# A change to a kernel

A Trainium2 kernel in raw Bass. Each change is traced through the code before it is run; then its result is given, and at the end why.

## The inputs

From the reference program:

~~~python
kernel_name = 'mk_prb_d2_jaxref_r8_4bf721'
~~~

The reference program's inputs, by name, type and shape:

~~~text
L0_attn_x: float32 [2, 1024, 512]
L0_attn_Wqkv: float32 [512, 384]
L0_attn_bqkv: float32 [384]
L0_attn_Wo: float32 [128, 512]
L0_attn_bo: float32 [512]
L0_ffn_W_res: float32 [16, 512]
L0_ffn_W_pre: float32 [4, 512]
L0_ffn_W_post: float32 [4, 512]
L0_ffn_H_res_base: float32 [4, 4]
L0_ffn_H_pre_base: float32 [4]
L0_ffn_H_post_base: float32 [4]
L0_ffn_gate: float32 [1]
L0_ffn_W_branch: float32 [128, 128]
L1_attn_Wq: float32 [4096, 512]
L1_attn_Wk_down: float32 [256, 512]
L1_attn_Wv_down: float32 [256, 512]
L1_attn_Wk_up: float32 [1024, 256]
L1_attn_Wv_up: float32 [1024, 256]
L1_attn_Wo: float32 [512, 4096]
L1_ffn_weight: float32 [512, 512]
L1_ffn_lora_A: float32 [8, 512, 16]
L1_ffn_lora_B: float32 [8, 16, 512]
L1_ffn_gw1: float32 [32, 512]
L1_ffn_gb1: float32 [32]
L1_ffn_ln_gamma: float32 [32]
L1_ffn_ln_beta: float32 [32]
L1_ffn_gw2: float32 [8, 32]
L1_ffn_gb2: float32 [8]
~~~

## The kernel

This version passes the check below. Parts that the changes do not touch are left out, as marked.

~~~python
from contextlib import ExitStack
import numpy as np
import concourse.bass as bass
from concourse import mybir
F32 = mybir.dt.float32
F32R = mybir.dt.float32r
BF16 = mybir.dt.bfloat16
ALU = mybir.AluOpType
ACT = mybir.ActivationFunctionType
AX = mybir.AxisListType
P = 128
B, S, HID = 2, 1024, 512
N = B * S
NT = N // P
TB = S // P
CH = HID // P
D = 128
LN_EPS = 1e-5
RMS_EPS = 1.1920929e-07
NS = 4
NZ = NS * NS
NLOG = NZ + 2 * NS
TAU = 0.1
SINKHORN_ITERS = 50
SINKHORN_CHUNK = 25
LATER_CHUNK = 20
PARTS, EARLY_HALVES = 2, 32
HEADS, KV_HEADS = 32, 8
REP = HEADS // KV_HEADS
# ... lines 30 to 33 left out
EXP, TOPK, RANK = 8, 2, 16
GH = 4 * EXP
# ... lines 36 to 40 left out
class Shared:
    def __init__(self, nc):
        self.nc, self.own, self.cleared = nc, [], []
    def semaphore(self, name):
        self.own.append(self.nc.alloc_semaphore(name))
        return self.own[-1]
    def end_stage(self):
        while self.cleared:
            self.nc.release_semaphore(self.cleared.pop())
# ... lines 50 to 53 left out
XT, WQ, WO, REST, SCALING, KEPT = 34, 66, 82, 98, 202, 204
def placed(nc, name, kb, shape, dt=F32):
    return nc.alloc_sbuf_tensor_at(name, shape, dt, offset=BASE + int(kb * 1024))
class Column:
    def __init__(self, nc, kb, end):
        self.nc, self.at, self.end = nc, kb, end
# ... lines 60 to 65 left out
def mm3(pe, out, terms, start=True, stop=True):
    n = len(terms)
    for i, (wh, wl, xh, xl) in enumerate(terms):
        pe.matmul(out, wh, xh, start=start and i == 0, stop=False)
        pe.matmul(out, wh, xl, start=False, stop=False)
        last = pe.matmul(out, wl, xh, start=False, stop=stop and i == n - 1)
    return last
def f32(ap):
    return ap.bitcast(F32)
# ... lines 75 to 78 left out
def turned_part(x):
    return x.rearrange("p t i j -> p t j i")
def part_of(x, k):
    return x[:, k * (TB // PARTS):(k + 1) * (TB // PARTS)]
def wide_rows(x):
    return x.unsqueeze(3).to_broadcast([P, x.shape[1], NS, NS])
def wide_cols(x):
    return x.unsqueeze(2).to_broadcast([P, x.shape[1], NS, NS])
def layer0_project(nc, a, m, bank):
    with ExitStack() as ctx:
        def sem(name):
            return m.semaphore(name)
        xT0_h, xT0_l = placed(nc, "xT0_h", XT, [P, CH, N], F32R), placed(nc, "xT0_l", WQ, [P, CH, N], F32R)
        wqkv = m.xn0[:, NT - 3:NT, :].rearrange("p t c -> p (t c)").rearrange("p (c f) -> p c f", c=CH)
        weights = Column(nc, 162, 178)
        wqkv2_h, wqkv2_l = weights("wqkv2_h", [P, CH, 3 * D], F32R), weights("wqkv2_l", [P, CH, 3 * D], F32R)
        wlog, lgT = weights("wlog", [P, CH, P]), weights("lgT0", [NLOG, 512])
        logs = Column(nc, 190, 194)
# ... lines 97 to 108 left out
        xn, x1 = m.xn0, m.acc
        Z, K, T = m.sk_z, m.sk_k, m.mix
# ... lines 111 to 119 left out
        head_done, k_ok = sem("a_head"), sem("a_k")
        scaled, summed, factor_ok = ([sem(f"a_{n}{i}") for i in range(PARTS)] for n in ("scaled", "summed", "factor"))
        TQ = 4
# ... lines 123 to 144 left out
        def _(pool):
            pool.memset(m.ident[:], 0.0).then_inc(const, 1)
# ... lines 147 to 168 left out
            def add_bo(t):
                pool.tensor_tensor(x1[:, t, :], x1[:, t, :], bo, ALU.add).then_inc(bo_ok, 1)
# ... lines 171 to 185 left out
            pool.wait_ge(k_ok, 1)
            for half in range(EARLY_HALVES):
                for k in range(PARTS):
                    factor = wide_rows(part_of(m.sk_row, k)) if half % 2 else wide_cols(part_of(m.sk_col, k))
                    pool.wait_ge(factor_ok[k], half + 1)
                    pool.tensor_tensor(part_of(T, k), part_of(K, k), factor, ALU.mult).then_inc(scaled[k], 1)
# ... lines 192 to 195 left out
        def _(dve):
            done = 0
            def after(ins):
                nonlocal done
                done += 1
                ins.then_inc(head_done, 1)
                dve.wait_ge(head_done, done)
            def stat(t):
                dve.bn_stats(st[:, t, :], x1[:, t, :]).then_inc(st_done, 1)
# ... lines 205 to 260 left out
            between = {0: [(stat, 12)], 1: [(stat, 13)], 2: [(low_xT, 8)], 3: [(stat, 14)], 4: [(low_xT, 9), (stat, 15)], 5: [(aggregate, 3)],
                       7: [(low_xT, 10)], 9: [(low_xT, 11)], 10: [(norm, 12)], 11: [(norm, 13)], 12: [(norm, 14)], 13: [(norm, 15)],
                       14: [(low_xT, 12)], 15: [(low_xT, 13)], 17: [(post, 2)], 18: [(low_xT, 14)], 20: [(low_xT, 15)], 29: [(post, 3)]}
            for half in range(EARLY_HALVES):
                for k in range(PARTS):
                    by = turned_part(part_of(T, k)) if half % 2 else part_of(T, k)
                    dve.wait_ge(scaled[k], half + 1)
                    dve.tensor_reduce(part_of(m.sk_sum, k), by, AX.X, ALU.add).then_inc(summed[k], 1)
                    dve.wait_ge(summed[k], half + 1)
                    dve.reciprocal(part_of(m.sk_col if half % 2 else m.sk_row, k), part_of(m.sk_sum, k)).then_inc(factor_ok[k], 1)
# ... lines 271 to 274 left out
        def _(act):
# ... lines 276 to 279 left out
            act.activation(wlogT_h[:], wlog[:], ACT.Copy).then_inc(wl_hi, 1)
            act.activation(wqkv2_h[:], wqkv, ACT.Copy).then_inc(wq_hi, 1)
            def high_xT(*tiles):
                for t in tiles:
                    act.wait_ge(xT_mm, t + 1)
                    act.activation(xT0_h[:, :, t * P:t * P + P], turn_bank(t)[:].rearrange("p (c t) -> p c t", c=CH),
                                   ACT.Copy).then_inc(xT_hi, 1)
            def take_lg(n):
# ... lines 288 to 290 left out
                act.activation(lgT[:], bank[5][0:NLOG, :], ACT.Copy).then_inc(lgT_ok, 1)
            def take_q(n):
# ... lines 293 to 295 left out
                act.activation(m.q0[:, 512 * n:512 * n + 512], bank[2][:], ACT.Identity, bias=bq[:, 0:1], scale=SCALE).then_inc(qk_ok, 1)
            def take_k(n):
                act.wait_ge(job_mm, 3 * n + 2)
                act.activation(m.k0[:, 512 * n:512 * n + 512], bank[3][:], ACT.Identity, bias=bqkv[:, 1:2]).then_inc(qk_ok, 1)
# ... lines 300 to 304 left out
            def take_v(n):
                act.wait_ge(v_mm, n + 1)
                act.activation(m.v0[:, TQ * n:TQ * n + TQ, :], bank[6][:].rearrange("p (t d) -> p t d", t=TQ),
                               ACT.Copy).then_inc(v_ok, 1)
# ... lines 309 to 313 left out
            act.activation(K[:], Z[:], ACT.Exp).then_inc(k_ok, 1)
            for k in range(PARTS):
                act.activation(part_of(m.sk_col, k), part_of(m.sk_lcol, k), ACT.Exp).then_inc(factor_ok[k], 1)
# ... lines 317 to 343 left out
        def _(pe):
            pe.wait_ge(const, 5)
            def turn_x(*tiles):
                for t in tiles:
# ... lines 348 to 350 left out
                    for c in range(CH):
                        last = pe.transpose(turn_bank(t)[:, c * P:(c + 1) * P], xn[:, t, c * P:(c + 1) * P], m.ident[:])
                    last.then_inc(xT_mm, 1)
            def product(bk, wh, wl, out, n):
                cols = slice(512 * n, 512 * n + 512)
                pe.wait_ge(xT_lo, TQ * (n + 1))
                return mm3(pe, bk, [(wh[:, c, out], wl[:, c, out], xT0_h[:, c, cols], xT0_l[:, c, cols]) for c in range(CH)])
            def logits(n):
# ... lines 359 to 362 left out
                product(bank[5][:], wlogT_h, wlogT_l, slice(0, P), n).then_inc(lgj_mm, 1)
            def job(n, k):
# ... lines 365 to 370 left out
                product(bank[2 + k][:], wqkv2_h, wqkv2_l, slice(k * D, k * D + D), n).then_inc(job_mm, 1)
            def turn_v(n):
# ... lines 373 to 375 left out
                for k in range(TQ):
                    last = pe.transpose(bank[6][:, k * D:k * D + D], vT[:, k * P:k * P + P], m.ident[:])
                last.then_inc(v_mm, 1)
            def turn_lg(n):
# ... lines 380 to 382 left out
                for k in range(TQ):
                    last = pe.transpose(log_place(n)[:, k * NLOG:(k + 1) * NLOG], lgT[:, k * P:k * P + P], m.ident[0:NLOG, 0:NLOG])
                last.then_inc(lg_mm, 1)
# ... lines 386 to 419 left out
def layer0_mix(nc, a, m, bank, bank2):
    with ExitStack() as ctx:
        def sem(name):
            return m.semaphore(name)
        sb = Column(nc, 196, SCALING)
        UQ = 4
        UNITS = NT // UQ
        Z, K = m.sk_z, m.sk_k
        T, rw, gate = m.mix, m.rw, m.gate
        sm, row, col, lrow, lcol = m.sk_sum, m.sk_row, m.sk_col, m.sk_lrow, m.sk_lcol
        rws, rwm = sb("rw_s", [P, NT, 2]), sb("rw_m", [P, NT, 2])
        probs = placed(nc, "probs0", XT, [P, 2, UQ, S])
        shares = placed(nc, "shares", WQ, [P, UQ, NS, D])
        y = placed(nc, "y", 154, [P, NT, D])
        PT_SLOTS = 3
        turned = Column(nc, 162, 178)
        pT, oT = turned("pT0", [P, PT_SLOTS, 512]), turned("oT0", [P, 512])
        wbr, wo0 = turned("wbr", [P, D]), turned("wo0", [P, HID])
        bo = sb("bo0", [1, HID])
        nmax, rsum, rinv = sb("nmax0", [P, NT]), sb("rsum0", [P, NT]), sb("rinv0", [P, NT])
        xn, x1 = m.xn0, m.acc
        w_in, gate_in, gate_ok, later = sem("b_w_in"), sem("b_gate_in"), sem("b_gate"), sem("b_later")
        chain, rw_exp = sem("b_chain"), sem("b_rwexp")
        scaled, summed, factor_ok = ([sem(f"b_{n}{i}") for i in range(PARTS)] for n in ("scaled", "summed", "factor"))
        k_ok, factors, logs_ok, z_ok, mix_ok = sem("b_k"), sem("b_factors"), sem("b_logs"), sem("b_z"), sem("b_mix")
        xp_ok, xp_mm, xpT_ok, y_mm, y_ok = (sem("b_" + n) for n in ("xp", "xpmm", "xpT", "ymm", "y"))
        s_mm, smax, p_exp, p_inv = (sem("b_" + n) for n in ("smm", "smax", "pexp", "pinv"))
# ... lines 447 to 457 stand in the diff
            sp.dma_start(gate[:, 0:1], a["gate"]).then_inc(gate_in, 16)
            sp.dma_start(wbr[:], a["w_branch"]).then_inc(w_in, 16)
            sp.dma_start(wo0[:], a["w_out0"]).then_inc(w_in, 16)
            sp.dma_start(bo[:], a["small0"][0:1, 3 + NLOG:SMALL0]).then_inc(w_in, 16)
            sp.wait_ge(m.copied, 16 * m.COPIES)
            for (_, low), src in zip(m.right[0], (m.gw1_s, m.la_s, m.lb_s, m.wf_s, m.dn_s)):
                sp.dma_start(f32(low[:]), src).then_inc(m.ffn_in, 16)
            sp.dma_start(m.xn_s, xn[:, TB:NT, :]).then_inc(later, 16)
            sp.wait_ge(y_ok, 4)
            sp.dma_start(m.y_s, y[:, TB:NT, :]).then_inc(later, 16)
# ... lines 468 to 483 stand in the diff
            def after(ins):
                nonlocal done
                done += 1
                ins.then_inc(chain, 1)
                dve.wait_ge(chain, done)
            pq = m.logits[:, :, NZ:NLOG].rearrange("p t (k n) -> p t k n", k=2)
            wide = lambda x: x[:].unsqueeze(3).to_broadcast([P, NT, 2, NS])
            def weights_max(_):
                after(dve.tensor_reduce(rwm[:], pq, AX.X, ALU.max))
                after(dve.tensor_tensor(rw[:], pq, wide(rwm), ALU.subtract))
                assert done == RW_MAX
            def weights(_):
                dve.wait_ge(rw_exp, 1)
                after(dve.tensor_reduce(rws[:], rw[:], AX.X, ALU.add))
                after(dve.reciprocal(rwm[:], rws[:]))
                after(dve.tensor_tensor(rw[:], rw[:], wide(rwm), ALU.mult))
                assert done == RW_DONE
            def gates(_):
                dve.wait_ge(gate_ok, 1)
                after(dve.tensor_scalar(gate[:, 1:2], gate[:, 1:2], 1.0, None, ALU.add))
                after(dve.reciprocal(gate[:, 2:3], gate[:, 1:2]))
                after(dve.tensor_scalar(gate[:, 3:4], gate[:, 2:3], -1.0, 1.0, ALU.mult, ALU.add))
                assert done == GATE
            def later_head(_):
                z = m.z1[:]
                after(dve.tensor_scalar(z, m.logits[:, TB:NT, 0:NZ].rearrange("p t (i j) -> p t i j", i=NS), 1.0 / TAU, None, ALU.mult))
                after(dve.tensor_reduce(m.sm1[:], z, AX.X, ALU.max))
                after(dve.tensor_tensor(z, z, wide_rows(m.sm1[:]), ALU.subtract))
                after(dve.tensor_reduce(m.lcol1[:], turned_part(z), AX.X, ALU.max))
                after(dve.tensor_tensor(z, z, wide_cols(m.lcol1[:]), ALU.subtract))
                assert done == LATER_HEAD
            def maximum(t):
                dve.wait_ge(s_mm, t + 1)
                dve.tensor_reduce(nmax[:, t:t + 1], bank2[2 + 2 * (t % 2)], AX.X, ALU.max, negate=True).then_inc(smax, 1)
            def invert(t):
                dve.wait_ge(p_exp, t + 1)
                dve.reciprocal(rinv[:, t:t + 1], rsum[:, t:t + 1]).then_inc(p_inv, 1)
# ... lines 521 to 558 stand in the diff
            mix = ours.rearrange("p t i j -> p t (i j)")
# ... lines 560 to 566 stand in the diff
                    for t in tiles:
                        if j == NS:
                            dve.wait_ge(y_ok, t // 4 + 1)
                        dve.wait_ge(*ready[t])
                        for i in range(NS):
                            into = x1[:, t, i * D:i * D + D]
                            dve.scalar_tensor_tensor(out=into, in0=xn[:, t, j * D:(j + 1) * D] if j < NS else y[:, t, :],
                                                     scalar=T[:, t, i, j:j + 1] if j < NS else rw[:, t, 1, i:i + 1], in1=into,
                                                     op0=ALU.mult, op1=ALU.add).then_inc(mixed, 1)
                        mixes += NS
                        ready[t] = mixed, mixes
                        for step, unit_tile in between.pop(at, ()):
# ... lines 579 to 613 stand in the diff
                        if qt == 0:
                            take_y(unit - 1)
                        for j in TURNS[qt]:
                            n = TB * (unit - 1) + j
                            act.wait_ge(t_mm, n + 1)
# ... lines 619 to 660 stand in the diff
                pe.wait_ge(xp_ok, UQ * NS * (n + 1))
                if n:
                    pe.wait_ge(t_ok, TB * n)
                for k in range(UQ):
                    for j in range(NS):
                        last = pe.matmul(bank[0][:, k * P:(k + 1) * P], shares[:, k, j, :], m.ident[:], start=j == 0, stop=j == NS - 1)
                last.then_inc(xp_mm, 1)
            def branch(n):
                pe.wait_ge(xpT_ok, n + 1)
# ... lines 670 to 686 stand in the diff
                            if n >= 2:
                                pe.wait_ge(t_ok, n - 1)
                            for k in range(UQ):
                                ins = pe.transpose(bank[n % 2][:, k * P:(k + 1) * P], probs[:, (unit - 1) % 2, k, j * P:(j + 1) * P], m.ident[:])
                            ins.then_inc(t_mm, 1)
                        if qt == 0:
                            if unit == 1:
                                pe.wait_ge(w_in, 48)
                            branch(unit - 1)
                            pe.wait_ge(p_exp, UQ * unit)
                            turn(0)
                            pe.wait_ge(y_ok, unit)
                            turn(1)
                        for j in WEIGHS[qt]:
                            n = TB * (unit - 1) + j
                            pe.wait_ge(t_ok, n + 1)
                            if j == 0 and unit > 1:
                                pe.wait_ge(x1_ok, UQ * (unit - 1))
                            pe.matmul(bank[6][:], m.v0[:, bp * TB + j, :], pT[:, n % PT_SLOTS, :], start=j == 0,
# ... lines 706 to 720 stand in the diff
                    e = (NS + 1) * n + j
# ... lines 722 to 728 stand in the diff
        def sem(name):
            return m.semaphore(f"c{b}_{name}")
        def at(name, kb, shape, dt=F32):
            return placed(nc, f"{name}{b}", kb, shape, dt)
        first, final = b == 0, b == B - 1
        TQ, HALVES = 4, 2
        x1 = m.acc[:, TB * b:TB * b + TB, :]
        xT_h, xT_l = m.xT[b][:, 0], m.xT[b][:, 1]
        RIGHT = m.right[b]
        (gw1_h, gw1_l), (la_h, la_l), (lb_h, lb_l), (wf_h, wf_l), (dn_h, dn_l) = RIGHT
        up_h, up_l = at("up_h", 98, [P, 2, LC, KVW], F32R), at("up_l", 114, [P, 2, LC, KVW], F32R)
        cmp_h, cmp_l = at("cmp_h", 130, [P, 2 * LC, S], F32R), at("cmp_l", 146, [P, 2 * LC, S], F32R)
        SLOTS = 4
        xn, st_kv = at("xn1", 162, [P, TB, HID]), at("kv_out", 162, [P, SLOTS, 2, 512], F32R)
        tmpT = at("tmpT", 190, [P, S])
        tmpT_first = at("tmpT_first", 178, [P, S])
        dn_parts = tuple(x[:].rearrange("p c (g k e) -> p c g k e", g=KV_HEADS, k=2) for x in (dn_h, dn_l))
        col = Column(nc, 194, KEPT)
        sb = lambda name, shape, dt=F32: col(f"{name}{b}", shape, dt)
# ... lines 748 to 755 left out
        gates, score, rev = sb("gates", [P, TB, EXP]), sb("score", [P, TB, EXP]), sb("rev", [P, TB, EXP])
# ... lines 757 to 765 left out
        st_done, mv_done, var_eps, rstd_ok, xn_ok = sem("st"), sem("mv"), sem("var"), sem("rstd"), sem("xn")
# ... lines 767 to 769 left out
        chain, hvar, hrstd, diff, ediff, cnt_mm = (sem(n) for n in ("chain", "hvar", "hrstd", "diff", "ediff", "cnt"))
# ... lines 771 to 784 left out
        def _(sp):
            sp.dma_start(small[:], a["small1"]).then_inc(w_in, 16)
            if first:
# ... lines 788 to 791 left out
                for k, (high, low) in enumerate(RIGHT):
                    sp.dma_start(m.parts[k][:, 0], f32(high[:])).then_inc(parts_out, 16)
                    sp.dma_start(m.parts[k][:, 1], f32(low[:])).then_inc(parts_out, 16)
                sp.wait_ge(w_lo, 16)
                for k, up in enumerate((up_h, up_l)):
                    sp.dma_start(m.up_parts[:, k], f32(up[:])).then_inc(parts_out, 16)
            else:
                for k in (3, 0, 1, 4, 2):
                    for j, part in enumerate(RIGHT[k]):
                        sp.dma_start(f32(part[:]), m.parts[k][:, j]).then_inc(p_in[k], 16)
                for k, up in enumerate((up_h, up_l)):
                    sp.dma_start(f32(up[:]), m.up_parts[:, k]).then_inc(p_in[5], 16)
            for w, (kind, i, n) in enumerate(ups):
# ... lines 805 to 817 left out
                if w == 2:
                    if first:
                        sp.wait_ge(lr_ok, HALVES)
                        sp.dma_start(m.tmp_s, tmpT[:]).then_inc(spilled, 16)
                    else:
                        sp.dma_start(tmpT_first[:], m.tmp_s).then_inc(tmp_in, 16)
            for i in range(SLOTS):
                sp.wait_ge(stored[i], 16 * len(range(i, len(ups), SLOTS)))
            if first:
                sp.wait_ge(parts_out, 16 * 12)
                sp.wait_ge(spilled, 16)
        @block.gpsimd
        def _(pool):
            pool.memset(mhalf[:], -0.5).then_inc(const, 1)
            for e in range(EXP):
                pool.memset(rev[:, :, e:e + 1], float(EXP - e)).then_inc(const, 1)
            pool.wait_ge(const, 1 + EXP)
            def split_low(high, low):
# ... lines 836 to 842 stand in the diff
                pool.wait_ge(mv_done, TQ * (n + 1))
                pool.tensor_scalar(veps[:, cols], mv[:, cols, 1], 1.0, LN_EPS, ALU.mult, ALU.add).then_inc(var_eps, 1)
                pool.wait_ge(var_eps, n + 1)
                pool.tensor_tensor(rstd[:, cols], veps[:, cols], mhalf[:, cols], ALU.pow).then_inc(rstd_ok, 1)
            if first:
                for high, low in ((gw1_h, gw1_l), (la_h, la_l), (dn_h, dn_l), (lb_h, lb_l)):
                    split_low(high[:], low[:])
                for kv in range(2):
                    pool.wait_ge(p_in[kv], 16)
                    for c in range(LC):
                        for k in range(2):
                            ks = slice(512 * k, 512 * k + 512)
                            pool.tensor_tensor(up_h[:, kv, c, ks], f32(up_l[:, kv, c, ks]), m.zero[:].to_broadcast([P, 512]), ALU.add).then_inc(w_hi, 1)
                            pool.wait_ge(w_hi, 4 * kv + 2 * c + k + 1)
                            pool.tensor_tensor(up_l[:, kv, c, ks], f32(up_l[:, kv, c, ks]), f32(up_h[:, kv, c, ks]), ALU.subtract).then_inc(w_lo, 1)
                pool.wait_ge(bo_in, 16)
                for t in range(TB, NT):
# ... lines 860 to 865 left out
        def latent_parts(d, bk):
            pr, n = downs[d]
            for half in range(2):
                for odd in range(2):
                    rows = slice(odd * 64, odd * 64 + 64)
                    cols = slice((2 * pr + half) * P + n * 64, (2 * pr + half) * P + n * 64 + 64)
# ... lines 872 to 874 left out
        def _(dve):
            def stats(n):
                for t in range(TQ * n, TQ * n + TQ):
                    dve.bn_stats(stat[:, t, :], x1[:, t, :]).then_inc(st_done, 1)
# ... lines 879 to 881 left out
            def norm(t):
                dve.wait_ge(rstd_ok, t // TQ + 1)
                dve.wait_ge(mv_done, t // TQ * TQ + TQ)
                dve.tensor_scalar(xn[:, t, :], x1[:, t, :], mv[:, t, 0:1], rstd[:, t:t + 1], ALU.subtract,
                                  ALU.mult).then_inc(xn_ok, 1)
            def low_xT(t):
                dve.wait_ge(xT_hi, t + 1)
                cols = slice(t * P, t * P + P)
                dve.tensor_tensor(xT_l[:, :, cols], bank[t % 2][:].rearrange("p (c t) -> p c t", c=CH),
                                  f32(xT_h[:, :, cols]), ALU.subtract).then_inc(xT_lo, 1)
            def add_main(t):
                dve.wait_ge(main_mm, t + 1)
                dve.wait_ge(xn_ok, t + 1)
                dve.tensor_tensor(x1[:, t, :], x1[:, t, :], bank[MAIN_BANKS[t % 2]][:], ALU.add).then_inc(main_ok, 1)
# ... lines 896 to 898 left out
            def low_latent(d):
                dve.wait_ge(dn_hi, d + 1)
                for high, low, src in latent_parts(d, bank[DOWN_BANKS[d % 3]]):
                    last = dve.tensor_tensor(low, src, f32(high), ALU.subtract)
                last.then_inc(dn_ok, 1)
# ... lines 904 to 908 left out
            def after(ins):
                nonlocal steps
                steps += 1
                ins.then_inc(chain, 1)
                dve.wait_ge(chain, steps)
# ... lines 914 to 916 left out
            def gating():
                dve.wait_ge(h_ok, HALVES)
                after(dve.tensor_reduce(hstat[:, 0, :], h[:], AX.X, ALU.add))
# ... lines 920 to 924 left out
                after(dve.tensor_reduce(hstat[:, 1, :], hs[:], AX.X, ALU.add))
# ... lines 926 to 936 left out
                for e in range(EXP):
                    yield
                    after(dve.tensor_tensor(hs[:], h[:], gw2[:, e, :].unsqueeze(1).to_broadcast([P, TB, GH]), ALU.mult))
                    after(dve.tensor_reduce(gates[:, :, e], hs[:], AX.X, ALU.add))
                yield
                after(dve.tensor_tensor(gates[:], gates[:], gb2.unsqueeze(1).to_broadcast([P, TB, EXP]), ALU.add))
                for k in range(TOPK):
                    after(dve.tensor_reduce(top[:, k, :], gates[:], AX.X, ALU.max))
                    after(dve.tensor_tensor(score[:], gates[:], bc(top[:, k, :]), ALU.is_ge))
                    yield
                    after(dve.tensor_tensor(score[:], score[:], rev[:], ALU.mult))
                    after(dve.tensor_reduce(best[:], score[:], AX.X, ALU.max))
                    yield
                    after(dve.tensor_tensor(pick[:, :, k, :], score[:], bc(best[:]), ALU.is_equal))
                    if k + 1 < TOPK:
                        after(dve.scalar_tensor_tensor(out=gates[:], in0=pick[:, :, k, :], scalar=-1e38, in1=gates[:],
# ... lines 953 to 995 left out
            if final:
# ... lines 997 to 1003 left out
                for n in range(2 * HALVES):
# ... lines 1005 to 1011 left out
                    if n == 2:
                        dve.wait_ge(lr_ok, HALVES)
# ... lines 1014 to 1025 left out
        def _(act):
            def high_xT(t):
                act.wait_ge(xT_mm, t + 1)
                act.activation(xT_h[:, :, t * P:t * P + P], bank[t % 2][:].rearrange("p (c t) -> p c t", c=CH),
                               ACT.Copy).then_inc(xT_hi, 1)
            def hidden(n):
# ... lines 1032 to 1036 left out
                act.activation(tmpT[:, 512 * n:512 * n + 512], bank[3][:], ACT.Copy).then_inc(lr_ok, 1)
            def high_latent(d):
                act.wait_ge(dn_mm, d + 1)
                for high, _, src in latent_parts(d, bank[DOWN_BANKS[d % 3]]):
                    last = act.activation(high, src, ACT.Copy)
                last.then_inc(dn_hi, 1)
# ... lines 1043 to 1053 left out
            for w in range(len(ups)):
# ... lines 1055 to 1058 left out
                act.activation(st_kv[:, slot, 0, :], bank[UP_BANKS[w % 6]], ACT.Copy).then_inc(kv_hi, 1)
                if w == GATE_EXP:
                    act.wait_ge(diff, 1)
                    act.activation(tg[:, 1, :], best[:], ACT.Exp).then_inc(ediff, 1)
            if final:
                for n in range(2 * HALVES):
# ... lines 1065 to 1067 left out
                    act.activation(m.tw_h[:], m.tw[:], ACT.Copy).then_inc(tw_hi, 1)
        @block.tensor
        def _(pe):
            def turn_x(t):
# ... lines 1072 to 1074 left out
                for c in range(CH):
                    last = pe.transpose(bank[t % 2][:, c * P:(c + 1) * P], xn[:, t, c * P:(c + 1) * P], m.ident[:])
                last.then_inc(xT_mm, 1)
# ... lines 1078 to 1100 left out
            def turn_h(n):
# ... lines 1102 to 1104 left out
                for k in range(TQ):
                    last = pe.transpose(bank[7][:, k * GH:(k + 1) * GH], hT[:, k * P:(k + 1) * P], m.ident[0:GH, 0:GH])
                last.then_inc(ht_mm, 1)
# ... lines 1108 to 1119 left out
            def up(w):
                kind, i, n = ups[w]
                if w == 0:
                    pe.wait_ge(dn_ok, len(downs))
                    pe.wait_ge(lr_ok, HALVES)
                    pe.wait_ge(h_ok, HALVES)
# ... lines 1126 to 1129 left out
                if kind == "k":
                    if first and i == 0 and n in (0, 4):
                        pe.wait_ge(w_lo, 11 + n // 4)
                    ks, ts = slice(n * D, n * D + D), slice(i * 512, i * 512 + 512)
# ... lines 1134 to 1161 left out
            if final:
                pe.wait_ge(diff, 2)
                pe.matmul(bank[4][:, 0:TOPK * EXP], m.ones[:], m.counts[:, 0], start=True, stop=True).then_inc(cnt_mm, 1)
                for n in range(2 * HALVES):
# ... lines 1166 to 1170 left out
                    for k in range(TQ):
                        last = pe.transpose(bank[0][:, k * P:(k + 1) * P], m.wexp[:, k, :, :].rearrange("p e r -> p (e r)"), m.ident[:])
                    last.then_inc(wx_mm, 1)
# ... lines 1174 to 1176 left out
                    for t in range(TQ * n, TQ * n + TQ):
# ... lines 1178 to 1181 left out
                        mm3(pe, bank[MAIN_BANKS[t % 2]][:], [(m.tw_h[:, ts], m.tw_l[:, ts], lb_h[:], lb_l[:])]).then_inc(lora_mm, 1)
def layer1_attention(nc, a, m, bank, bank2, out, b):
    with ExitStack() as ctx:
        def sem(name):
            return m.semaphore(f"{name}{b}")
# ... lines 1187 to 1198 left out
        PT_SLOTS = 3
        pT = sb("pT", [P, PT_SLOTS, 2, REP * P], F32R)
        oT = sb("oT", [P, 2, 2, REP * P], F32R)
        free = sb("free", [P, 4])
        nmax, rsum, rinv = (sb(n, [P, TB, REP]) for n in ("nmax", "rsum", "rinv"))
# ... lines 1204 to 1206 left out
        s_mm, s_max, p_exp, p_inv, p_ok, p_last = (sem("e_" + n) for n in ("s_mm", "s_max", "p_exp", "p_inv", "p_ok", "p_last"))
# ... lines 1208 to 1211 left out
        if mixes_later:
            later_x, later_y, product = sb("later_x", [P, HID]), sb("later_y", [P, D]), sb("product", [P, NS, D])
            later_in, mixed = sem("e_later_in"), sem("e_mixed")
            scaled, summed, factor_ok = sem("e_scaled"), sem("e_summed"), sem("e_factor")
            logs_ok, z_ok, k_ok, share, share_ok = (sem("e_" + n) for n in ("logs", "z", "k", "share", "share_ok"))
# ... lines 1217 to 1228 left out
            def factors(half):
# ... lines 1230 to 1251 left out
        def steps(last):
# ... lines 1253 to 1270 left out
            def scores(u, h, behind=2, then=2, maximum=0):
                emit("scores", u, h)
                if maximum:
                    later(maximum, "max", u, h)
                else:
                    order.append(("max", u, h))
                later(maximum + behind, "probs", u, h)
                later(maximum + behind + then, "norm", u, h)
# ... lines 1279 to 1352 left out
        def _(sp):
# ... lines 1354 to 1364 left out
            def loads(it, g, mixed_now=()):
# ... lines 1366 to 1374 left out
                sp.wait_ge(s_mm, it * SC + SC)
# ... lines 1376 to 1403 left out
        def _(pool):
# ... lines 1405 to 1412 left out
            def mixing(t):
                x = m.acc[:, TB * (b + 1) + t, :].rearrange("p (i c) -> p i c", i=NS)
                pool.wait_ge(later_in, 32 * (t + 1))
                for j in range(NS + 1):
# ... lines 1417 to 1421 left out
                    pool.tensor_tensor(product[:], stream.unsqueeze(1).to_broadcast([P, NS, D]),
                                       weight.unsqueeze(2).to_broadcast([P, NS, D]), ALU.mult).then_inc(mixed, 1)
                    pool.wait_ge(mixed, n + 1)
                    pool.tensor_tensor(x, x, product[:], ALU.add).then_inc(mixed, 1)
                    yield
            def body(it, last, beside=iter(())):
                for kind, *arg in steps(last):
# ... lines 1429 to 1434 left out
                    if kind == "norm" and arg[1] < REP - 1:
# ... lines 1436 to 1438 left out
                        pool.tensor_tensor(p, p, rinv[:, u, h:h + 1].to_broadcast([P, (TB - u) * P]), ALU.mult).then_inc(p_ok, 1)
# ... lines 1440 to 1446 left out
                    if mixes_later and it == recentred and (kind, *arg) == ("heads", 0):
                        pool.wait_ge(k_ok, 1)
# ... lines 1449 to 1451 left out
            def scaling(half):
                pool.wait_ge(factor_ok, factors(half))
                pool.tensor_tensor(T1, m.k1[:], over_rows(m.row1) if half % 2 else over_cols(m.col1), ALU.mult).then_inc(scaled, 1)
# ... lines 1455 to 1469 left out
        def _(dve):
# ... lines 1471 to 1475 left out
            def factor(half):
                dve.wait_ge(scaled, half + 1)
                by = T1 if half % 2 == 0 else T1.rearrange("p t i j -> p t j i")
                dve.tensor_reduce(m.sm1[:], by, AX.X, ALU.add).then_inc(summed, 1)
                dve.wait_ge(summed, half + 1)
                dve.reciprocal((m.col1 if half % 2 else m.row1)[:], m.sm1[:]).then_inc(factor_ok, 1)
            def recentre():
                dve.wait_ge(logs_ok, 2)
                dve.tensor_tensor(m.z1[:], m.z1[:], over_rows(m.lrow1), ALU.add).then_inc(z_ok, 1)
                dve.wait_ge(z_ok, 1)
                dve.tensor_tensor(m.z1[:], m.z1[:], over_cols(m.lcol1), ALU.add).then_inc(z_ok, 1)
                dve.memset(m.col1[:], 1.0).then_inc(factor_ok, 1)
            def finish():
                mix = T1.rearrange("p t i j -> p t (i j)")
                dve.wait_ge(factor_ok, factors(halves))
                dve.tensor_tensor(T1, m.k1[:], over_rows(m.row1), ALU.mult).then_inc(share, 1)
                dve.wait_ge(share, 1)
                dve.tensor_tensor(T1, T1, over_cols(m.col1), ALU.mult).then_inc(share, 1)
                dve.wait_ge(share, 2)
                dve.tensor_scalar(mix, mix, m.gate[:, 2:3], None, ALU.mult).then_inc(share, 1)
                dve.wait_ge(share, 3)
                dve.tensor_scalar(mix[:, :, 0:NZ:NS + 1], mix[:, :, 0:NZ:NS + 1], m.gate[:, 3:4], None, ALU.add).then_inc(share_ok, 1)
            def body(it, last):
                for kind, *arg in steps(last):
# ... lines 1500 to 1506 left out
                    if kind == "max":
                        h = arg[1]
                        off, n, _ = columns(u)
                        dve.wait_ge(s_mm, it * SC + (REP * u + h + 1))
                        dve.sem_inc(s_seen, 1)
                        row = bank2[2 * (h % 2)][:, off:off + n]
# ... lines 1513 to 1588 left out
        def _(pe):
# ... lines 1590 to 1594 left out
            def body(it, last):
                for kind, *arg in steps(last):
                    u = arg[0]
                    if kind == "scores":
# ... lines 1599 to 1610 left out
                        qs = slice(i * P, i * P + P)
# ... lines 1612 to 1669 left out
def program(nc, a, out):
    with ExitStack() as ctx:
        psum = ctx.enter_context(nc.psum_tensor("psum", [P, 8 * 512], F32))
        bank = [psum[:, 512 * i:512 * i + 512] for i in range(8)]
# ... lines 1674 to 1677 left out
        m.ident, m.ones, m.zero = consts("ident", [P, P]), consts("ones", [P, P]), consts("zero", [P, 1])
# ... lines 1679 to 1686 left out
        m.mix, m.rw = kept("mix", [P, NT, NS, NS]), kept("rw", [P, NT, 2, NS])
# ... lines 1688 to 1703 left out
        m.ffn_in, m.ffn_hi, m.copied = (ctx.enter_context(nc.semaphore(n)) for n in ("ffn_in", "ffn_hi", "copied"))
# ... lines 1705 to 1707 left out
        m.q0, m.k0, m.v0 = placed(nc, "q0", 130, [P, N]), placed(nc, "k0", 138, [P, N]), placed(nc, "v0", 146, [P, NT, D])
        m.logits = placed(nc, "logits", 194, [P, NT, NLOG])
        m.xT, m.wq, m.wo, m.right = [], [], [], []
# ... lines 1711 to 1778 left out
~~~

## The check

Each version is built for the chip and then run in the instruction-level simulator with its race detector on. The run must end, and the outputs must be finite and agree with the reference within bounds. A version can fail by a data race, a semaphore race, a deadlock, NaN or inf, wrong values, a read of memory that it has not written, or a refusal by the build. The simulator fills memory that was never written with NaN and refuses most reads of bytes that still belong to an earlier tile.

## Change 1, to the kernel above

~~~diff
--- before.py
+++ after.py
@@ -447,11 +447,13 @@
         t_mm, t_ok, pv_mm = (sem("b_" + n) for n in ("tmm", "t", "pv"))
         o_ok, wo_mm, x1_ok, mixed = (sem("b_" + n) for n in ("o", "womm", "x1", "mixed"))
         part_ok, part_mm, added = sem("b_part"), sem("b_partmm"), sem("b_added")
-        RW_MAX, RW_DONE, GATE, LATER_HEAD = 2, 5, 8, 13
+        RW_MAX, RW_DONE, GATE, LATER_HEAD = 2, 6, 9, 14
         TURNS, WEIGHS = ((0, 1, 2), (3, 4), (5, 6), (7,)), ((0,), (1, 2), (3, 4), (5, 6, 7))
-        FIRST_MAX, PER_UNIT = 3, 17
-        BY_ACT, SHARE_SLOTS = range(TB - 3, TB), UQ
-        CHUNKS = (SINKHORN_ITERS - SINKHORN_CHUNK - EARLY_HALVES // 2, SINKHORN_CHUNK)
+        FIRST_MAX, PER_UNIT, HALVES = 7, 20, 2 * SINKHORN_ITERS - EARLY_HALVES
+        BY_ACT, SHARE_SLOTS = range(TB - 3, TB), 8
+        slots = placed(nc, "slots", XT, [P, SHARE_SLOTS, NS, D])
+        def out_bank(t):
+            return bank[(7, 6, 0, 1)[t % UQ] if t >= NT - UQ else 7 - t % 2][:]
         block = ctx.enter_context(nc.Block())
         @block.sync
         def _(sp):
@@ -468,16 +470,13 @@
             sp.wait_ge(later, 32)
         @block.gpsimd
         def _(pool):
-            for part, count in enumerate(CHUNKS):
-                if part:
-                    pool.wait_ge(k_ok, 1)
-                have = 2 * CHUNKS[0] * part + part + 1
-                with pool.Fori(0, count) as it:
-                    for half in range(2):
-                        for k in range(PARTS):
-                            factor = wide_rows(part_of(row, k)) if half else wide_cols(part_of(col, k))
-                            pool.wait_ge(factor_ok[k], it * 2 + (have + half))
-                            pool.tensor_tensor(part_of(T, k), part_of(K, k), factor, ALU.mult).then_inc(scaled[k], 1)
+            pool.wait_ge(k_ok, 1)
+            with pool.Fori(0, HALVES // 2) as it:
+                for half in range(2):
+                    for k in range(PARTS):
+                        factor = wide_rows(part_of(row, k)) if half else wide_cols(part_of(col, k))
+                        pool.wait_ge(factor_ok[k], it * 2 + (1 + half))
+                        pool.tensor_tensor(part_of(T, k), part_of(K, k), factor, ALU.mult).then_inc(scaled[k], 1)
         @block.vector
         def _(dve):
             done = 0
@@ -521,38 +520,35 @@
             def add_heads(t):
                 dve.wait_ge(wo_mm, t + 1)
                 dve.wait_ge(p_inv, t + 1)
-                dve.scalar_tensor_tensor(out=x1[:, t, :], in0=bank[7 - t % 2][:], scalar=rinv[:, t:t + 1], in1=x1[:, t, :],
+                dve.scalar_tensor_tensor(out=x1[:, t, :], in0=out_bank(t), scalar=rinv[:, t:t + 1], in1=x1[:, t, :],
                                          op0=ALU.mult, op1=ALU.add).then_inc(x1_ok, 1)
-            between = {0: [(weights_max, 0)], 2: [(weights, 0)], 5: [(gates, 0)], 9: [(later_head, 0)]}
-            for t in range(NT):
-                at = FIRST_MAX + PER_UNIT * (t // UQ)
-                k = t % UQ
-                between.setdefault(at + 4 * k, []).append((maximum, t))
-                between.setdefault(at + 4 * k + 3, []).append((invert, t))
-                between.setdefault(at + PER_UNIT + (14 if t // UQ < UNITS - 1 else 5) + k, []).append((add_heads, t))
+            between = {0: [(weights, 0)], 1: [(maximum, 2)], 3: [(maximum, 3)], 4: [(gates, 0)], 5: [(later_head, 0)],
+                       6: [(invert, t) for t in range(UQ)]}
+            for t in range(UQ, NT):
+                at = FIRST_MAX + PER_UNIT * (t // UQ - 1) + 5 * (t % UQ)
+                between.setdefault(at, []).append((maximum, t))
+                between.setdefault(at + 4, []).append((invert, t))
+            for t in range(NT - UQ):
+                between.setdefault(FIRST_MAX + PER_UNIT * (t // UQ + 1) + (1, 2, 4, 5)[t % UQ], []).append((add_heads, t))
+            weights_max(0)
+            dve.wait_ge(logs_ok, 2)
+            after(dve.tensor_tensor(Z[:], Z[:], wide_rows(lrow[:]), ALU.add))
+            dve.tensor_tensor(Z[:], Z[:], wide_cols(lcol[:]), ALU.add).then_inc(z_ok, 1)
             for k in range(PARTS):
-                dve.sem_inc(factor_ok[k], 1)
-            for part, count in enumerate(CHUNKS):
-                before = 2 * CHUNKS[0] * part
-                if part:
-                    dve.wait_ge(logs_ok, 2)
-                    after(dve.tensor_tensor(Z[:], Z[:], wide_rows(lrow[:]), ALU.add))
-                    dve.tensor_tensor(Z[:], Z[:], wide_cols(lcol[:]), ALU.add).then_inc(z_ok, 1)
-                    for k in range(PARTS):
-                        dve.memset(part_of(col, k), 1.0).then_inc(factor_ok[k], 1)
-                for half in range(before, before + 2 * count):
-                    for k in range(PARTS):
-                        by = turned_part(part_of(T, k)) if half % 2 else part_of(T, k)
-                        dve.wait_ge(scaled[k], half + 1)
-                        dve.tensor_reduce(part_of(sm, k), by, AX.X, ALU.add).then_inc(summed[k], 1)
-                        dve.wait_ge(summed[k], half + 1)
-                        dve.reciprocal(part_of(col if half % 2 else row, k), part_of(sm, k)).then_inc(factor_ok[k], 1)
-                    for step, t in between.pop(half, ()):
-                        step(t)
+                dve.memset(part_of(col, k), 1.0).then_inc(factor_ok[k], 1)
+            maximum(0)
+            maximum(1)
+            for half in range(HALVES):
                 for k in range(PARTS):
-                    dve.wait_ge(factor_ok[k], before + part + 1 + 2 * count)
-                if part == 0:
-                    dve.sem_inc(factors, 1)
+                    by = turned_part(part_of(T, k)) if half % 2 else part_of(T, k)
+                    dve.wait_ge(scaled[k], half + 1)
+                    dve.tensor_reduce(part_of(sm, k), by, AX.X, ALU.add).then_inc(summed[k], 1)
+                    dve.wait_ge(summed[k], half + 1)
+                    dve.reciprocal(part_of(col if half % 2 else row, k), part_of(sm, k)).then_inc(factor_ok[k], 1)
+                for step, t in between.pop(half, ()):
+                    step(t)
+            for k in range(PARTS):
+                dve.wait_ge(factor_ok[k], 1 + HALVES)
             ours = T[:, 0:TB]
             after(dve.tensor_tensor(ours, K[:], wide_rows(row[:]), ALU.mult))
             after(dve.tensor_tensor(ours, ours, wide_cols(col[:]), ALU.mult))
@@ -560,7 +556,7 @@
             after(dve.tensor_scalar(mix, mix, gate[:, 2:3], None, ALU.mult))
             dve.tensor_scalar(mix[:, :, 0:NZ:NS + 1], mix[:, :, 0:NZ:NS + 1], gate[:, 3:4], None, ALU.add).then_inc(mix_ok, 1)
             dve.wait_ge(mix_ok, 1)
-            mixes, at = 0, 2 * sum(CHUNKS)
+            mixes, at = 0, HALVES
             ready = {t: (x1_ok, t + 1) for t in range(TB)}
             for tiles in ((0, 1), (2, 3, 4)):
                 for j in range(NS + 1):
@@ -579,35 +575,48 @@
                             step(unit_tile)
                         at += 1
             assert not between, (at, between)
+            for t in range(NT - UQ, NT):
+                add_heads(t)
             for n, t in enumerate(BY_ACT):
                 dve.wait_ge(part_mm, (NS + 1) * (n + 1))
                 dve.wait_ge(x1_ok, t + 1)
                 dve.tensor_tensor(x1[:, t, :], x1[:, t, :], bank[2 + n][:], ALU.add).then_inc(added, 1)
         @block.scalar
         def _(act):
+            act.activation(lrow[:], row[:], ACT.Ln).then_inc(logs_ok, 1)
+            act.activation(lcol[:], col[:], ACT.Ln).then_inc(logs_ok, 1)
+            act.wait_ge(z_ok, 1)
+            act.activation(K[:], Z[:], ACT.Exp).then_inc(k_ok, 1)
+            act.wait_ge(chain, RW_MAX)
+            act.activation(rw[:], rw[:], ACT.Exp).then_inc(rw_exp, 1)
             act.wait_ge(gate_in, 16)
             act.activation(gate[:, 1:2], gate[:, 0:1], ACT.Exp, scale=-1.0).then_inc(gate_ok, 1)
-            act.wait_ge(chain, RW_MAX)
-            act.activation(rw[:], rw[:], ACT.Exp).then_inc(rw_exp, 1)
-            def share(n):
-                act.wait_ge(chain, RW_DONE)
-                for k in range(UQ):
-                    t = UQ * n + k
-                    for j in range(NS):
-                        act.activation(shares[:, k, j, :], xn[:, t, j * D:(j + 1) * D], ACT.Copy,
-                                       scale=rw[:, t, 0, j:j + 1]).then_inc(xp_ok, 1)
+            def share(t):
+                if t == 0:
+                    act.wait_ge(chain, RW_DONE)
+                if t >= UQ:
+                    act.wait_ge(xp_mm, t // UQ)
+                for j in range(NS):
+                    act.activation(shares[:, t % UQ, j, :], xn[:, t, j * D:(j + 1) * D], ACT.Copy,
+                                   scale=rw[:, t, 0, j:j + 1]).then_inc(xp_ok, 1)
             def turn_xp(n):
                 act.wait_ge(xp_mm, n + 1)
                 act.activation(y[:, UQ * n:UQ * n + UQ, :].rearrange("p t d -> p (t d)"), bank[0][:], ACT.Copy).then_inc(xpT_ok, 1)
             def take_y(n):
                 act.wait_ge(y_mm, n + 1)
                 act.activation(y[:, UQ * n:UQ * n + UQ, :].rearrange("p t d -> p (t d)"), bank[1][:], ACT.Copy).then_inc(y_ok, 1)
-            def logs():
-                act.wait_ge(factors, 1)
-                act.activation(lrow[:], row[:], ACT.Ln).then_inc(logs_ok, 1)
-                act.activation(lcol[:], col[:], ACT.Ln).then_inc(logs_ok, 1)
-                act.wait_ge(z_ok, 1)
-                act.activation(K[:], Z[:], ACT.Exp).then_inc(k_ok, 1)
+            def product(e):
+                t, j = BY_ACT[e // (NS + 1)], e % (NS + 1)
+                if e == 0:
+                    act.wait_ge(mix_ok, 1)
+                if e >= SHARE_SLOTS:
+                    act.wait_ge(part_mm, e - SHARE_SLOTS + 1)
+                for i in range(NS):
+                    act.activation(slots[:, e % SHARE_SLOTS, i, :], xn[:, t, j * D:(j + 1) * D] if j < NS else y[:, t, :], ACT.Copy,
+                                   scale=T[:, t, i, j:j + 1] if j < NS else rw[:, t, 1, i:i + 1]).then_inc(part_ok, 1)
+            (gw_h, gw_l), (la_h, la_l), (lb_h, lb_l), (wf_h, wf_l), (dn_h, dn_l) = m.right[0]
+            def weight_high(high, low):
+                act.activation(high, f32(low), ACT.Copy).then_inc(m.ffn_hi, 1)
             for unit in range(UNITS + 1):
                 for qt in range(UQ):
                     if unit:
@@ -619,42 +628,34 @@
                             if n >= PT_SLOTS:
                                 act.wait_ge(pv_mm, n - PT_SLOTS + 1)
                             act.activation(pT[:, n % PT_SLOTS, :], bank[n % 2][:], ACT.Copy).then_inc(t_ok, 1)
+                            if unit == UNITS and j % 2:
+                                product(j // 2)
                     if unit < UNITS:
                         t = UQ * unit + qt
                         act.wait_ge(smax, t + 1)
                         act.activation(probs[:, unit % 2, qt, :], bank2[2 + 2 * (t % 2)], ACT.Exp, bias=nmax[:, t:t + 1],
                                        accum_out=rsum[:, t:t + 1]).then_inc(p_exp, 1)
-                        if t == 1:
-                            share(0)
-                        if t == 2:
+                        share(t)
+                        if t == UQ:
                             act.wait_ge(chain, LATER_HEAD)
                             act.activation(m.k1[:], m.z1[:], ACT.Exp)
                             act.activation(m.col1[:], m.lcol1[:], ACT.Exp)
+                        if unit == 2:
+                            if qt == 0:
+                                act.wait_ge(m.ffn_in, 16 * 5)
+                            weight_high(wf_h[:, qt, :], wf_l[:, qt, :])
+                            if qt:
+                                high, low = m.right[0][qt - 1]
+                                weight_high(high[:], low[:])
                 if unit:
                     act.wait_ge(pv_mm, TB * unit)
                     act.activation(oT[:], bank[6][:], ACT.Copy).then_inc(o_ok, 1)
-                if 0 < unit < UNITS:
-                    share(unit)
-                if unit == 0:
-                    logs()
                 if unit < UNITS:
                     turn_xp(unit)
-                if unit == 2:
-                    act.wait_ge(m.ffn_in, 16 * 5)
-                    for high, low in m.right[0][:-1]:
-                        act.activation(high[:], f32(low[:]), ACT.Copy).then_inc(m.ffn_hi, 1)
-            act.wait_ge(mix_ok, 1)
-            for n, t in enumerate(BY_ACT):
-                for j in range(NS + 1):
-                    e = (NS + 1) * n + j
-                    if e >= SHARE_SLOTS:
-                        act.wait_ge(part_mm, e - SHARE_SLOTS + 1)
-                    for i in range(NS):
-                        act.activation(shares[:, e % SHARE_SLOTS, i, :], xn[:, t, j * D:(j + 1) * D] if j < NS else y[:, t, :], ACT.Copy,
-                                       scale=T[:, t, i, j:j + 1] if j < NS else rw[:, t, 1, i:i + 1]).then_inc(part_ok, 1)
-            act.wait_ge(part_mm, (NS + 1) * len(BY_ACT))
-            high, low = m.right[0][-1]
-            act.activation(high[:], f32(low[:]), ACT.Copy).then_inc(m.ffn_hi, 1)
+            for e in range(TB // 2, (NS + 1) * len(BY_ACT)):
+                product(e)
+                if e == SHARE_SLOTS:
+                    weight_high(dn_h[:], dn_l[:])
         @block.tensor
         def _(pe):
             def branch_in(n):
@@ -670,17 +671,24 @@
                 for k in range(UQ):
                     last = pe.matmul(bank[1][:, k * P:(k + 1) * P], y[:, UQ * n + k, :], wbr[:], start=True, stop=True)
                 last.then_inc(y_mm, 1)
+            def scores(t):
+                if t >= 2:
+                    pe.wait_ge(p_exp, t - 1)
+                for half in range(2):
+                    ks = slice(t // TB * S + 512 * half, t // TB * S + 512 * half + 512)
+                    last = pe.matmul(bank[2 + 2 * (t % 2) + half][:], m.q0[:, t * P:t * P + P], m.k0[:, ks], start=True, stop=True)
+                last.then_inc(s_mm, 1)
+            def head_out(t):
+                if t % UQ >= 2 and t < NT - UQ:
+                    pe.wait_ge(x1_ok, t - 1)
+                qs = slice(t % UQ * P, t % UQ * P + P)
+                pe.matmul(out_bank(t), oT[:, qs], wo0[:], start=True, stop=True).then_inc(wo_mm, 1)
             for unit in range(UNITS + 1):
-                b, bp = unit * UQ // TB, (unit - 1) * UQ // TB
+                bp = (unit - 1) * UQ // TB
                 for qt in range(UQ):
                     if unit < UNITS:
-                        t = UQ * unit + qt
-                        if t >= 2:
-                            pe.wait_ge(p_exp, t - 1)
-                        for half in range(2):
-                            ks = slice(b * S + 512 * half, b * S + 512 * half + 512)
-                            last = pe.matmul(bank[2 + 2 * (t % 2) + half][:], m.q0[:, t * P:t * P + P], m.k0[:, ks], start=True, stop=True)
-                        last.then_inc(s_mm, 1)
+                        if qt or not unit:
+                            scores(UQ * unit + qt)
                     if unit:
                         def turn(j):
                             n = TB * (unit - 1) + j
@@ -706,15 +714,17 @@
                                       stop=j == TB - 1).then_inc(pv_mm, 1)
                             if j + 2 < TB:
                                 turn(j + 2)
+                if unit + 1 < UNITS:
+                    scores(UQ * unit + UQ)
                 if unit:
                     pe.wait_ge(o_ok, unit)
-                    for t in range(UQ * unit - UQ, UQ * unit):
-                        if t >= 2:
-                            pe.wait_ge(x1_ok, t - 1)
-                        qs = slice(t % UQ * P, t % UQ * P + P)
-                        pe.matmul(bank[7 - t % 2][:], oT[:, qs], wo0[:], start=True, stop=True).then_inc(wo_mm, 1)
+                    head_out(UQ * unit - UQ)
+                    head_out(UQ * unit - UQ + 1)
                 if unit < UNITS:
                     branch_in(unit)
+                if unit:
+                    head_out(UQ * unit - UQ + 2)
+                    head_out(UQ * unit - UQ + 3)
             pe.wait_ge(p_exp, NT)
             for n, t in enumerate(BY_ACT):
                 for j in range(NS + 1):
@@ -722,7 +732,7 @@
                     pe.wait_ge(part_ok, NS * (e + 1))
                     if j == 0:
                         pe.matmul(bank[2 + n][:], m.ones[0:1, :], bo[:], start=True, stop=False)
-                    pe.matmul(bank[2 + n][:], m.ident[:], shares[:, e % SHARE_SLOTS, :, :].rearrange("p i d -> p (i d)"), start=False,
+                    pe.matmul(bank[2 + n][:], m.ident[:], slots[:, e % SHARE_SLOTS, :, :].rearrange("p i d -> p (i d)"), start=False,
                               stop=j == NS).then_inc(part_mm, 1)
 def layer1_inputs(nc, a, m, bank, b):
     with ExitStack() as ctx:
@@ -836,7 +846,7 @@
                 pool.tensor_tensor(low, f32(low), f32(high), ALU.subtract).then_inc(w_lo, 1)
             for n in range(HALVES):
                 if first:
-                    pool.wait_ge(m.ffn_hi, 5)
+                    pool.wait_ge(m.ffn_hi, TB)
                     for c in (2 * n, 2 * n + 1):
                         split_low(wf_h[:, c], wf_l[:, c])
                 cols = slice(TQ * n, TQ * n + TQ)
~~~

### Trace

1. The diff in order.
 - Constants: RW_DONE 6, GATE 9, LATER_HEAD 14, FIRST_MAX 7, PER_UNIT 20, HALVES = 100 - 32 = 68. `slots` is new at XT, and `out_bank` is new (banks 7, 6, 0, 1 for the last four tiles).
 - Pool: one Fori of 34 trips behind `k_ok`.
 - DVE: recentring moves to the front, the `between` table is rebuilt, and four `add_heads` calls go to the end.
 - ACT: the logs move to the front, `share` works per tile, `product` is new, and the weight copies are spread out.
 - PE: `scores(4u+4)` moves to the end of unit u, and `head_out` is split around `branch_in`.
 - The last matmuls read `slots`; layer 1 waits for `ffn_hi` at TB.

2. Chain counts. `weights_max` gives 2 and the Z add gives 3. `weights` adds 3 (6), `gates` adds 3 (9) and `later_head` adds 5 (14). All four asserts hold.

3. Does the front of the stage order its buffers? ACT computes lrow and lcol and raises `logs_ok` to 2. DVE waits for 2, then updates Z with a chain wait between the two adds, raises `z_ok`, and only afterwards overwrites `col` with 1.0. ACT writes K after `z_ok`; Pool reads K after `k_ok` and `col` after `factor_ok[k]` reaches 1. In half h DVE waits for `scaled[k]` at h+1, and Pool's next factor wait is 1+h+1, which each reciprocal supplies. The last value is 1+68, as the final wait asks. Closed.

4. `slots` is 8*4*128*4 = 16 KiB at 34..50, which is `probs[:, 0]`. Could a product overwrite probabilities still to be turned? Products start in ACT unit 4, where PE turns read `probs[:, 3 % 2]` = slot 1. Slot 0 was last read by unit 3's turns, and ACT waited for `t_mm` up to 24 in unit 3. No overlap in time.

5. `ffn_hi`: unit 2 gives four `wf` slices plus three whole weights (gw1, la, lb), 7 in all, and `weight_high(dn_h[:], dn_l[:])` at e = 8 gives 8 = TB. The count agrees.

6. The `between` table, by hand. `maximum(t)` for t = 4, 5, 6, 7, 8, 9 falls at halves 7, 12, 17, 22, 27, 32. `invert(t)` is four later: 11, 16, 21, 26, 31, 36. `add_heads(0..3)` falls at 7+20+(1, 2, 4, 5) = 28, 29, 31, 32. The maximum/invert loop fills the table first, so half 31 holds [invert(8), add_heads(2)] and half 32 holds [maximum(9), add_heads(3)].

7. Units 0 and 1. `maximum(0)` and `(1)` precede the halves, and `(2)` and `(3)` sit at 1 and 3. ACT's `share(0)` needs chain 6, supplied at half 0, and the four inverts at half 6 need `p_exp` 4, supplied in unit 0. PE ends unit 0 with `scores(4)` (`p_exp` 3) and `branch_in(0)`. In unit 1 no `x1_ok` wait stands before the head outputs, because of `unit > 1`. `maximum(8)` at half 27 finds `scores(8)`, issued at the end of unit 1 ahead of the head outputs. `add_heads(0)` and `(1)` at 28 and 29 find `head_out(0)` and `(1)`. So `x1_ok` stands at 2 after half 29. `head_out(2)` waits for `x1_ok` 1 and `head_out(3)` for 2; both are met. No stall so far.

8. Unit 2 on PE, qt = 0. `branch(1)`, `turn(0)`, the `y_ok` 2 wait and `turn(1)` come first. Then WEIGHS[0] = (0,): `pe.wait_ge(t_ok, n + 1)` with n = 8, and `if j == 0 and unit > 1: pe.wait_ge(x1_ok, UQ * (unit - 1))`, that is `x1_ok` >= 4. Only after that matmul does `if j + 2 < TB: turn(j + 2)` issue turn(2).

9. Unit 2 on ACT, qt = 0. After `take_y(1)`, TURNS[0] = (0, 1, 2) makes ACT wait for `t_mm` n+1 with n = 8, 9, 10, so 11 at the last. `t_mm` 11 comes from turn(2), which stands behind PE's `x1_ok` >= 4. The exponential of tile 8, which raises `p_exp` to 9, comes after that loop in ACT's program.

10. Can DVE bring `x1_ok` to 4 first? Its only increments in this stage are those of `add_heads`. At half 31 the first entry is `invert(8)`: `dve.wait_ge(p_exp, t + 1)` asks for 9. ACT's ninth `p_exp` needs `t_mm` 11, which needs PE past `x1_ok` 4, which needs `add_heads(2)` and `(3)`, standing behind `invert(8)` on DVE. `x1_ok` stays at 2.

11. Does anything break the cycle? `p_exp` rises only by ACT's one exponential per tile, and `t_mm` only by PE's turns. ACT and DVE queues are strict FIFO by the Trainium skill's PSUM page, and each wait here stands in its engine's own stream. Pool feeds only `scaled`. Even if half 31 passed, half 32 puts `maximum(9)` before `add_heads(3)`: it needs `s_mm` 10 from `scores(9)`, issued by PE in unit 2 at qt = 1, behind the same `x1_ok` wait. The cycle is met a second way.

12. Did the old table avoid this? Its `add_heads(0..3)` fell at 3+17+14+k = 34..37 and `invert(8)` at 37+3 = 40. At 37 `maximum(8)` came first, but `scores(8)` was issued at the top of unit 2's qt = 0, ahead of the `x1_ok` wait. So the old order put every add before the dependent invert, which the new one does not.

13. The remaining places, briefly. `head_out(10)` needs `x1_ok` 9, from `add_heads(8)` at 68, after `mix_ok`; that chain has no return edge. The last four tiles use banks 7, 6, 0 and 1 after `o_ok`, that is after ACT has copied bank 6 and taken every turn out of banks 0 and 1. No race appears in what runs before unit 2: `share(t)` from tile 4 on waits for `xp_mm` before rewriting `shares`, and `scores(t)` waits for `p_exp` t-1 before reusing its pair of banks.

14. Weighing: the only fault found is a three-engine cycle, DVE on `p_exp` 9, ACT on `t_mm` 11, PE on `x1_ok` 4. It depends on no timing, since every edge is a program order or a counted wait. The forecast is a hang in unit 2.

Verdict before the run: it deadlocks (chance of passing: 3 in 100).

### Result

The version deadlocked.

~~~text
DeadlockException: Deadlock detected!
simulate(): machine quiescent with 43 timeline(s) still parked — deadlock:
  core 0 I-1244: parked on SemWait { wait: SyncWait { sync_type: semaphore, id: 171, ant_name: Some("b_y"), wait_mode: sem_ge_imm, wait_value: Some(4), wait_reg: None }, receive_overhead_ns: 0 }
  core 0 I-1265: parked on SemWait { wait: SyncWait { sync_type: semaphore, id: 160, ant_name: Some("b_factor0"), wait_mode: sem_ge_reg, wait_value: None, wait_reg: Some("Pool_tmp_1262") }, receive_overhead_ns: 35 }
  core 0 I-1603: parked on SemWait { wait: SyncWait { sync_type: semaphore, id: 174, ant_name: Some("b_pexp"), wait_mode: sem_ge_imm, wait_value: Some(9), wait_reg: None }, receive_overhead_ns: 7 }
  core 0 I-2215: parked on SemWait { wait: SyncWait { sync_type: semaphore, id: 176, ant_name: Some("b_tmm"), wait_mode: sem_ge_imm, wait_value: Some(11), wait_reg: None }, receive_overhead_ns: 4 }
  core 0 I-2577: parked on SemWait { wait: SyncWait { sync_type: semaphore, id: 181, ant_name: Some("b_x1"), wait_mode: sem_ge_imm, wait_value: Some(4), wait_reg: None }, receive_overhead_ns: 29 }
[cut]
~~~

## Trying a fix

Steps 8 to 10 find it: `b_pexp` 9 is `invert(8)` on DVE, `b_tmm` 11 is ACT's third turn of unit 2, `b_x1` 4 is PE's guard of bank 6. That guard must stay, because `add_heads(3)` reads bank 6. All four adds must precede offset 4 of each unit, so the offsets change.

~~~diff
--- before.py
+++ after.py
@@ -530,5 +530,5 @@
                 between.setdefault(at + 4, []).append((invert, t))
             for t in range(NT - UQ):
-                between.setdefault(FIRST_MAX + PER_UNIT * (t // UQ + 1) + (1, 2, 4, 5)[t % UQ], []).append((add_heads, t))
+                between.setdefault(FIRST_MAX + PER_UNIT * (t // UQ + 1) + (1, 2, 3, 3)[t % UQ], []).append((add_heads, t))
             weights_max(0)
             dve.wait_ge(logs_ok, 2)
~~~

The adds fall at 28, 29, 30, 30, then 48 to 50 and 68 to 70, each group ahead of the dependent invert at 31 and 51 and of PE's next bank 6 guard. `head_out(2)` and `(3)` need only `x1_ok` 1 and 2, and `branch_in(1)` needs no later DVE step. No buffer or count changes. The risk is a second fault after unit 2, such as the early `dn_h` copy, whose placement is not printed. Chance of passing: 80 in 100.

The patched version passed the check.

The run confirms that the cycle is gone and that no other fault shows in the check; it was not run on a chip. The patch cures the fault without a new wait and gives up the separate halves for `add_heads(2)` and `add_heads(3)`. "All four adds must precede offset 4" is stricter than the fault needs: adds in the invert's own half but listed ahead of it would also do, and so would a later invert with both adds ahead of `maximum(9)` at half 32.

## Why change 1 failed

The rule comes from the code: each engine meets its waits in program order, so an add that a peer's guard counts may not stand behind a step that needs work from beyond that guard. Before the change the table kept every add of a group ahead of the next unit's first invert. A chip would hang too (not run); the Trainium skill's PSUM page calls the VectorE and ScalarE queues strict FIFO.

The trace in hindsight. The forecast was right, and steps 6 and 8 to 10 decided it. One false step: step 12, "At 37 `maximum(8)` came first". The old loop appended `add_heads(3)` to 37 at t = 3 and `maximum(8)` at t = 8, so the add came first; the conclusion that all four adds preceded `invert(8)` at 40 stands. The second cycle in step 11, through `maximum(9)` at 32, was never reached in the run, but it recounts correctly; the patched version does not have it, since its first four adds end at 30.

To carry over. When a table of deferred steps on one in-order engine is re-spaced, list each slot's entries in append order, and check that every step a peer's wait needs runs before the first step that waits on work behind that peer's wait.
